# A change to a kernel

A Trainium2 kernel in raw Bass. Each change is traced through the code before it is run; then its result is given, and at the end why.

## The inputs

The reference program's inputs, by name, type and shape:

~~~text
x: float32 [16, 100, 256]
ctx_512: float32 [16, 361, 128]
L0_attn_W_charge: float32 [1, 256]
L0_attn_b_charge: float32 [1]
L0_attn_W_shell: float32 [64, 256]
L0_attn_b_shell: float32 [64]
L0_attn_omega: float32 [32, 64]
L0_attn_rff_bias: float32 [32]
L0_attn_W_combine: float32 [64, 320]
L0_attn_W_v: float32 [256, 256]
L0_attn_b_v: float32 [256]
L0_attn_W_out: float32 [256, 256]
L0_attn_b_out: float32 [256]
L0_attn_log_temp: float32 []
L0_xattn_Wq: float32 [256, 256]
L0_xattn_bq: float32 [256]
L0_xattn_Wk: float32 [128, 256]
L0_xattn_bk: float32 [256]
L0_xattn_Wv: float32 [128, 256]
L0_xattn_bv: float32 [256]
L0_ffn_ln1_scale: float32 [256]
L0_ffn_ln1_shift: float32 [256]
L0_ffn_wq: float32 [256, 256]
L0_ffn_wk: float32 [256, 256]
L0_ffn_wv: float32 [256, 256]
L0_ffn_wo: float32 [256, 256]
L0_ffn_bo: float32 [256]
L0_ffn_ln2_scale: float32 [256]
L0_ffn_ln2_shift: float32 [256]
L0_ffn_gate_w: float32 [256, 8]
L0_ffn_w1: float32 [8, 256, 512]
L0_ffn_w2: float32 [8, 256, 512]
L0_ffn_w3: float32 [8, 512, 256]
L1_attn_wq: float32 [256, 256]
L1_attn_wk: float32 [256, 256]
L1_attn_wv: float32 [256, 256]
L1_attn_wo: float32 [256, 256]
L1_attn_gq: float32 [256]
L1_attn_gk: float32 [256]
L1_attn_gv: float32 [256]
L1_attn_go: float32 [256]
L1_xattn_Wq: float32 [256, 256]
L1_xattn_bq: float32 [256]
L1_xattn_Wk: float32 [128, 256]
L1_xattn_bk: float32 [256]
L1_xattn_Wv: float32 [128, 256]
L1_xattn_bv: float32 [256]
L1_xattn_Wo: float32 [256, 256]
L1_xattn_bo: float32 [256]
L1_ffn_gate_w: float32 [8, 256]
L1_ffn_Wg: float32 [8, 256, 128]
L1_ffn_Wu: float32 [8, 256, 128]
L1_ffn_Wd: float32 [8, 128, 256]
L1_ffn_sWg: float32 [256, 128]
L1_ffn_sWu: float32 [256, 128]
L1_ffn_sWd: float32 [128, 256]
~~~

## The kernel

This version passes the check below. Parts that the changes do not touch are left out, as marked.

~~~python
import math
from contextlib import ExitStack
import numpy as np
import concourse.bass as bass
from concourse import mybir
ACT = mybir.ActivationFunctionType
ALU = mybir.AluOpType
F32 = mybir.dt.float32
BF16 = mybir.dt.bfloat16
AX = mybir.AxisListType.X
NSEQ, S, D = 16, 100, 256
NB = 4
NG = NSEQ // NB
NT = NB * S
HB, HT = NB // 2, NB * S // 2
P = 128
DC = D // P
LC, DX = 361, 128
KC = 3
KW = 121
LP = KC * KW
NH, HD = 16, 16
HC = NH // DC
SH, RF, ORD = 64, 32, 5
E0, HID0 = 8, 512
E1, HID1 = 9, 128
MC0 = HID0 // P
W0 = DC * HID0 * 2 + MC0 * D
EPS = 1e-5
EPS_RMS = 1e-6
MAGIC = 12582912.0
TWO_PI_HI = 6.28125
TWO_PI_LO = 2 * math.pi - TWO_PI_HI
NEG = -1e30
MAGS = [math.sqrt(abs((-1.0) ** m / math.factorial(m)) + 1e-10) for m in range(ORD)]
RFF_SCALE = math.sqrt(2.0 / (2 * RF)) * math.sqrt(math.exp(-0.5))
PHI_SCALE2 = (MAGS[0] * RFF_SCALE) ** 2
WCOLS = [("A_in", DC * 321), ("A_omega", P), ("A_comb", 320), ("A_out", DC * D),
# ... lines 39 to 46 left out
NW = _o
COLS = {"rb": 0, "half_pi": 1, "B_bq": 2, "C_s": 4, "C_b": 6, "D_s": 8, "D_b": 10, "F_bq": 12, "F_bk": 14,
        "log_temp": 16}
RCOLS = [("A_in", 321), ("A_out", D), ("B_v", D), ("C_o", D), ("F_v", D), ("F_o", D),
# ... lines 51 to 55 left out
NR = _o
CCOLS = [("ident", P), ("ones", P), ("decay", S), ("causal", S), ("head", HC), ("before", 64), ("mhalf", 8), ("eps", 4)]
# ... lines 58 to 61 left out
NCST = _o
VU = 2 * HC * P
NVU = 6
class Signal:
    def __init__(self, sem, stride, base=0, turns=1):
        self.sem, self.stride, self.base, self.turns = sem, stride, base, turns
    def at(self, it, k=1, half=0):
        return it * self.stride + (self.base + self.turns * (k - 1) + half + 1)
    def free(self, it, k=1):
        return it * self.stride + k
def in_turn(*streams):
    streams = list(streams)
    while streams:
        for st in list(streams):
            if next(st, "over") == "over":
                streams.remove(st)
def decoder(nc, x_d, ctxT_d, ctx_d, w_d, r_d, c_d, wq_d, e0_d, e1_d, out_d):
    with ExitStack() as ctx:
        def sb(name, shape, dt=F32):
            return ctx.enter_context(nc.sbuf_tensor(name, shape, dt))
        def sig(name, stride=1, base=0):
            return Signal(ctx.enter_context(nc.semaphore(name)), stride, base)
        ps = ctx.enter_context(nc.psum_tensor("ps", [P, 8, 512], F32))
        wt = sb("wt", [P, NW])
        rows = sb("rows", [P, NR])
        cst = sb("cst", [P, NCST])
        wtern = sb("wtern", [P, 4, DC, D], BF16)
        experts = sb("experts", [P, 2 * W0 + 768])
        xall = sb("xall", [S, NSEQ, D])
        hT_all = sb("hT_all", [P, DC, NG * NT])
        gates_all = sb("gates_all", [S, NSEQ, 8])
        spread = sb("spread", [P, NVU, VU])
        probs = sb("probs", [S, 2, 800])
        probsT = sb("probsT", [P, 2, 800])
        headbd = sb("headbd", [P, 2, HC, S])
        xin = sb("xin", [S, NB, D])
        x = sb("x", [S, NB, D])
        y = sb("y", [S, NB, D])
        xn = sb("xn", [S, NB, D])
        hT = sb("hT", [P, DC, NT])
        qT = sb("qT", [P, DC, NT])
        kT = sb("kT", [P, 2, DC * LC + 80])
        ctxT = sb("ctxT", [P, NB, LP])
        identb = sb("identb", [P, P], BF16)
        causalb = sb("causalb", [S, NB, S], BF16)
        small = sb("small", [P, 512])
        xqT = sb("xqT", [P, DC, NT], BF16)
        xq = sb("xq", [S, NB, D], BF16)
        keysT = kT[:].rearrange("p s n -> p (s n)")[:, 0:DC * NT].rearrange("p (c n) -> p c n", c=DC)
        def wv(name, chunks=None, rows_=P):
            o, n = WOFF[name]
            v = wt[0:rows_, o:o + n]
            return v.rearrange("p (c n) -> p c n", c=chunks) if chunks else v
        def col(name, c=0, p=P):
            o = WOFF["cols"][0] + COLS[name] + c
            return wt[0:p, o:o + 1]
        def row(name, p=S):
            o, n = ROFF[name]
            return rows[0:p, o:o + n]
        def cs(name, p=P):
            o, n = COFF[name]
            return cst[0:p, o:o + n]
        ident = cs("ident")
        identS = ident[0:S, 0:S]
        scr = spread[:, 2:6, :].rearrange("p u n -> p (u n)")
        a_in = scr[0:S, 0:NB * 321].rearrange("p (b n) -> p b n", b=NB)
        a_sqw = scr[0:S, 1300:1300 + NB * P].rearrange("p (b n) -> p b n", b=NB)
# ... lines 129 to 136 left out
        a_phiT = scr[0:SH, 7460:7860]
        ctxk = scr[0:KW, 4300:4300 + NB * KC * DX].rearrange("p (b c n) -> p b c n", b=NB, c=KC)
        b_e = scr[0:S, 5900:5900 + NB * LP].rearrange("p (b n) -> p b n", b=NB)
        b_eT = scr[0:KW, 0:NB * KC * S].rearrange("p (b n) -> p b n", b=NB)
        decay = scr[0:S, 7360:7460]
        c_v = scr[0:S, 0:NB * D].rearrange("p (b n) -> p b n", b=NB)
        hid = spread[:, 0:2, :].rearrange("p u n -> p (u n)")[:, 0:2 * MC0 * NT].rearrange(
            "p (s c n) -> p s c n", s=2, c=MC0)
        silu = spread[:, 4, 0:2 * NT].rearrange("p (s n) -> p s n", s=2)
        f_e = probs[:].rearrange("p s n -> p (s n)")[:, 0:4 * LP].rearrange("p (s i n) -> p s i n", s=2, i=2)
        f_eT = probsT[0:KW].rearrange("p s n -> p (s n)")[:, 0:4 * KC * S].rearrange(
            "p (s i n) -> p s i n", s=2, i=2)
        g_hid, g_act = probsT[:, :, 0:NT], probsT[:, :, NT:2 * NT]
        sm_o = [0]
        def smt(n, p=S, shape=None):
            v = small[0:p, sm_o[0]:sm_o[0] + n]
            sm_o[0] += n
            return v.rearrange("p (b n) -> p b n", b=shape) if shape else v
        stats = smt(NB * 6, shape=NB)
        mv = smt(NB * 2, shape=NB)
        var_e, r1, r2, t1 = smt(4), smt(4), smt(4), smt(4)
        a_ss, a_rn, a_q, a_nm, a_sum, a_rs = smt(4), smt(4), smt(4), smt(4), smt(4), smt(4)
        b_qbk, b_mx, b_nm, b_sum, b_rs = smt(4), smt(4), smt(4), smt(4), smt(4)
        h_nm = smt(32, shape=2)
        h_sum = smt(64, shape=NB)
        h_rs = smt(64, shape=NB)
        g_s, g_e, g_rank = smt(32, shape=NB), smt(32, shape=NB), smt(32, shape=NB)
        g_m, g_r = smt(4), smt(4)
        wsum, wscale, wrecip = smt(4, P), smt(4, P), smt(4, P)
        tempc = smt(4, P)
        q_am, q_sc, q_isc = smt(4), smt(4), smt(12, shape=3)
        bq4 = smt(2, P)
        assert sm_o[0] <= 512
        ld = {n: sig("ld_" + n) for n in ("wt", "rows", "cst", "wq", "x", "ctxT", "ctxk", "ctxT3", "e1", "out")}
        ld_e0 = [sig(f"ld_e0_{i}") for i in range(2)]
        prep_abs = sig("prep_abs")
        prep_sum = sig("prep_sum")
        prep_b = sig("prep_b")
        prep_t = sig("prep_t")
        prep_e = sig("prep_e")
        x_free = sig("x_free")
        tern_go = sig("tern_go")
        names = {}
        def stage(prefix, table):
            for n, per in table.items():
                names[prefix + n] = sig(prefix + n, per)
        def halves(name, per, phase1, phase3=""):
            sem = ctx.enter_context(nc.semaphore(name))
            base = 0
            for stages in (phase1, phase3):
                for i, p in enumerate(stages):
                    names[f"{p}_{name}"] = Signal(sem, 2 * per * len(stages), base + 2 * per * i, 2)
                base += 2 * per * NG * len(stages)
        def shared(name, per, phase1, phase3):
            sem = ctx.enter_context(nc.semaphore(name))
            names[f"{phase1}_{name}"] = Signal(sem, per)
            names[f"{phase3}_{name}"] = Signal(sem, per, per * NG)
# ... lines 194 to 212 left out
            halves(n, per, "", "E")
        for n, per in {"bd": 8, "vs": 4, "s": 8, "sub": 8, "e": 8, "pTp": 8, "pT": 8, "av": 8, "rs": 1}.items():
            shared(n, per, "C", "E")
        stage("F_", {"kvp": 20, "kv": 20, "bd": 8, "s": 32, "nm": 32, "e": 32, "pTp": 32,
                     "pT": 32, "av": 32, "o": 4, "rs": 1})
        stage("G_", {"h": 9, "act": 9, "hid": 9, "o": 9, "acc": 9})
        m_h = sig("m_h", 4 * 8)
        m_act = sig("m_act", 4 * 8)
        m_hid = sig("m_hid", 4 * 8, 2)
        m_out = sig("m_out", 8, 8)
        m_acc = sig("m_acc", 8, 2)
        def W(e, name, it, k=1, half=0):
            e.wait_ge(names[name].sem, names[name].at(it, k, half))
        def inc(ins, name):
            ins.then_inc(names[name].sem, 1)
        def bank(b, p=P, n=512, lo=0):
            return ps[0:p, b, lo:lo + n]
        def seqs(h):
            return range(HB * h, HB * (h + 1))
        def own(h):
            return slice(HB * h, HB * (h + 1))
        def tok(h):
            return slice(HT * h, HT * (h + 1))
        def norm_dve(e, pre, g, h, src, xn_out):
            for b in seqs(h):
# ... lines 238 to 248 left out
            return ins
        def norm_pool(e, pre, g, h, eps2=None, fold=False):
            o = own(h)
            yield
# ... lines 253 to 269 left out
        def part(b0, n=HT, p=P, chunks=DC):
            return ps[0:p, b0, 0:chunks * n].rearrange("p (c n) -> p c n", c=chunks)
        def toT_pe(e, pre, g, h, name, b0, src, ready):
            yield
            W(e, ready[0], g, ready[1], h)
            for c in range(DC):
                for i, b in enumerate(seqs(h)):
                    ins = e.transpose(part(b0)[:, c, i * S:(i + 1) * S], src[:, b, c * P:(c + 1) * P], identS)
            inc(ins, pre + name)
# ... lines 279 to 288 left out
        def projT_pe(e, h, w, src, b0, name):
            for m in range(DC):
                for c in range(DC):
                    ins = e.matmul(part(b0)[:, m, :], w[:, c, m * P:(m + 1) * P], src[:, c, tok(h)],
                                   start=(c == 0), stop=(c == DC - 1))
            inc(ins, name)
        def proj_pe(e, h, w, srcT, b0, name):
            for i, b in enumerate(seqs(h)):
                for c in range(DC):
                    ins = e.matmul(ps[0:S, b0, i * D:(i + 1) * D], srcT[:, c, b * S:(b + 1) * S], w[:, c, :],
                                   start=(c == 0), stop=(c == DC - 1))
            inc(ins, name)
        def tokens(b0, p=S):
            return ps[0:p, b0, 0:HB * D].rearrange("p (b n) -> p b n", b=HB)
        def pair(b0, p=S):
            return ps[0:p, b0:b0 + 2, :].rearrange("p a (b n) -> p (a b) n", b=2)
        def diag(unit, p):
            base = spread[0:p, unit, :]
            return bass.AP(tensor=base.tensor, offset=base.offset,
                           ap=[list(base.ap[0]), [HC * P, DC], [P + HD, HC], [1, HD]])
        def window(unit, p, c, h):
            return spread[0:p, unit, (c * HC + h) * P:(c * HC + h + 1) * P]
        def spread_recips_pool(e, pre, g, h):
            yield
            W(e, pre + "rs", g)
            o = own(h)
            inc(e.tensor_tensor(xn[:, o, :].rearrange("p b (h d) -> p b h d", d=HD),
                                h_rs[:, o, :].unsqueeze(3).broadcast_to([S, HB, NH, HD]),
                                cs("ones", S)[:, 0:1].unsqueeze(2).unsqueeze(3).broadcast_to([S, HB, NH, HD]),
                                ALU.mult), pre + "rx")
        def self_pe(e, pre, it):
            def scores(u):
                b, c = divmod(u, 2)
                W(e, pre + "bd", it, u + 1)
                if u >= 2:
                    W(e, pre + "sub", it, u - 1)
                for i in range(2):
                    o = bank(2 * (u % 2) + i, S, 4 * S)
                    e.matmul(o, qT[:, c, b * S:(b + 1) * S],
                             headbd[:, u % 2, 4 * i:4 * i + 4, :].rearrange("p h n -> p (h n)"),
                             start=True, stop=False)
                    ins = e.matmul(o, identb[0:S, 0:S], causalb[:].rearrange("p h n -> p (h n)"),
                                   start=False, stop=True)
                inc(ins, pre + "s")
            def turn(u):
                W(e, pre + "e", it, u + 1)
                if u >= 1:
                    W(e, pre + "pT", it, u)
                for h in range(HC):
                    ins = e.transpose(ps[0:S, 4 + h // 4, (h % 4) * S:(h % 4 + 1) * S],
                                      probs[:, u % 2, h * S:(h + 1) * S], identS)
                inc(ins, pre + "pTp")
            def values(u):
                b, c = divmod(u, 2)
                W(e, pre + "pT", it, u + 1)
                W(e, pre + "vs", it, b + 1)
                for h in range(HC):
                    ins = e.matmul(ps[:, 6 + c, b * S:(b + 1) * S], window(b % 2, S, c, h),
                                   probsT[0:S, u % 2, h * S:(h + 1) * S], start=(h == 0), stop=(h == HC - 1))
                inc(ins, pre + "av")
            for u in range(2 * NB + 2):
                if u < 2 * NB:
                    scores(u)
                if 1 <= u <= 2 * NB:
                    turn(u - 1)
                if u >= 2:
                    values(u - 2)
        def self_dve(e, pre, it):
            def shift(u):
                W(e, pre + "s", it, u + 1)
                sc = ps[0:S, 2 * (u % 2):2 * (u % 2) + 2, 0:4 * S].rearrange("p a (h n) -> p a h n", h=4)
                nm = h_nm[:, u % 2, 0:HC].rearrange("p (a h) -> p a h", a=2)
                e.tensor_reduce(nm, sc, AX, ALU.max)
                e.drain()
                if u >= 2:
                    W(e, pre + "pTp", it, u - 1)
                for i in range(2):
                    ins = e.tensor_tensor(
                        probs[:, u % 2, i * 4 * S:(i + 1) * 4 * S].rearrange("p (h n) -> p h n", h=4),
                        sc[:, i, :, :], nm[:, i, :].unsqueeze(2).broadcast_to([S, 4, S]), ALU.subtract)
                inc(ins, pre + "sub")
            def total(u):
                b, c = divmod(u, 2)
                W(e, pre + "e", it, u + 1)
                e.tensor_reduce(h_sum[:, b, c * HC:(c + 1) * HC],
                                probs[:, u % 2, :].rearrange("p (h n) -> p h n", h=HC), AX, ALU.add)
            for u in range(2 * NB + 1):
                if u < 2 * NB:
                    shift(u)
                if u >= 1:
                    total(u - 1)
            e.drain()
            inc(e.reciprocal(h_rs, h_sum), pre + "rs")
        def self_act(e, pre, it):
            def expo(u):
                W(e, pre + "sub", it, u + 1)
                inc(e.activation(probs[:, u % 2, :], probs[:, u % 2, :], ACT.Exp), pre + "e")
            def evac(u):
                W(e, pre + "pTp", it, u + 1)
                if u >= 2:
                    W(e, pre + "av", it, u - 1)
                ins = e.activation(probsT[0:S, u % 2, :].rearrange("p (a n) -> p a n", a=2),
                                   ps[0:S, 4:6, 0:4 * S], ACT.Copy)
                inc(ins, pre + "pT")
            for u in range(2 * NB + 1):
                if u < 2 * NB:
                    expo(u)
                if u >= 1:
                    evac(u - 1)
        def self_pool(e, pre, it, vsrc):
            for u in range(2 * NB):
                b, c = divmod(u, 2)
                if u == 0:
                    W(e, pre + "kT", it, 1, 1)
                if u >= 2:
                    W(e, pre + "s", it, u - 1)
                inc(e.tensor_tensor(headbd[:, u % 2],
                                    keysT[:, c, b * S:(b + 1) * S].unsqueeze(1).broadcast_to([P, HC, S]),
                                    cs("head").unsqueeze(2).broadcast_to([P, HC, S]), ALU.mult), pre + "bd")
                if c == 0:
                    if b == 0:
                        W(e, pre + "v", it, 1, 1)
                    if b >= 2:
                        W(e, pre + "av", it, 2 * (b - 1))
                    inc(e.tensor_tensor(diag(b % 2, S), vsrc[:, b, :].rearrange("p (c h d) -> p c h d", c=DC, h=HC),
                                        cs("ones", S)[:, 0:1].unsqueeze(2).unsqueeze(3).broadcast_to([S, DC, HC, HD]),
                                        ALU.mult), pre + "vs")
        def gate_pe(e, pre, g, h, w):
            yield
            W(e, pre + "hT", g, 1, h)
            for i, b in enumerate(seqs(h)):
                for c in range(DC):
                    ins = e.matmul(ps[0:S, 4 * h + 1, i * 8:(i + 1) * 8], hT[:, c, b * S:(b + 1) * S], w[:, c, :],
                                   start=(c == 0), stop=(c == DC - 1))
            inc(ins, pre + "gs")
        def gate_act(e, pre, g, h):
            yield
            W(e, pre + "gm", g, 1, h)
            inc(e.activation(g_e[:, own(h), :], g_e[:, own(h), :], ACT.Exp), pre + "ge")
# ... lines 428 to 476 left out
        def _(e):
            def load_group(g):
                e.dma_start(xin[:], x_d[g]).then_inc(ld["x"].sem, 16)
                e.dma_start(ctxT[:], ctxT_d[g]).then_inc(ld["ctxT"].sem, 16)
                e.dma_start(ctxk, ctx_d[g]).then_inc(ld["ctxk"].sem, 16)
            e.dma_start(xin[:], x_d[0]).then_inc(ld["x"].sem, 16)
            e.dma_start(cst[:], c_d).then_inc(ld["cst"].sem, 16)
            e.dma_start(wt[:], w_d).then_inc(ld["wt"].sem, 16)
            e.dma_start(rows[:], r_d).then_inc(ld["rows"].sem, 16)
            e.dma_start(ctxT[:], ctxT_d[0]).then_inc(ld["ctxT"].sem, 16)
            e.dma_start(ctxk, ctx_d[0]).then_inc(ld["ctxk"].sem, 16)
            e.dma_start(experts[:, 0:4 * DC * D], wq_d).then_inc(ld["wq"].sem, 16)
            with e.Fori(0, NG - 1) as g:
                W(e, "B_oTp", g, 1, 1)
                load_group(g + 1)
            e.wait_ge(tern_go.sem, 1)
            with e.Fori(0, E0 // 2) as ep:
                for s in range(2):
                    e.wait_ge(m_out.sem, m_out.free(ep, NG * (s + 1)))
                    e.dma_start(experts[:, s * W0:(s + 1) * W0], e0_d[2 * ep + s]).then_inc(ld_e0[s].sem, 16)
            W(e, "B_oTp", NG - 1, 1, 1)
            e.dma_start(ctxT[:], ctxT_d[0]).then_inc(ld["ctxT3"].sem, 16)
            e.wait_ge(m_out.sem, m_out.at(E0 // 2 - 1, 2 * NG))
            e.dma_start(experts[:, 0:E1 * 768], e1_d).then_inc(ld["e1"].sem, 16)
            e.sem_inc(x_free.sem, 1)
            with e.Fori(0, NG - 1) as g:
                W(e, "F_kvp", g, 5 * NB)
                e.dma_start(ctxT[:], ctxT_d[g + 1]).then_inc(ld["ctxT3"].sem, 16)
                W(e, "G_acc", g, E1)
                e.dma_start(out_d[g], x[:]).then_inc(ld["out"].sem, 16)
# ... lines 507 to 512 left out
        def _(e):
# ... lines 514 to 519 left out
            def before_c(g, h):
# ... lines 521 to 586 left out
                W(e, "B_kqT", g, 1, h)
                e.wait_ge(ld["ctxT"].sem, g * 16 + 16)
                for i, b in bs:
                    ins = e.matmul(bank(b0 + 1 + i, S, LC), hT[:, 0, b * S:(b + 1) * S], ctxT[:, b, 0:LC],
# ... lines 591 to 619 left out
            def after_c(g, h):
                b0 = 4 * h
                yield from toT_pe(e, "C_", g, h, "rTp", b0, xn, ("C_rx", 1))
                yield
                W(e, "C_yT", g, 1, h)
                proj_pe(e, h, wv("C_o", DC), qT, b0 + 1, "C_out")
                yield from toT_pe(e, "D_", g, h, "hTp", b0, xn, ("D_xn", 1))
                yield from gate_pe(e, "D_", g, h, wv("D_gate", DC))
            with e.Fori(0, NG) as g:
                in_turn(before_c(g, 0), before_c(g, 1))
                W(e, "C_v", g, 1, 1)
                W(e, "C_kT", g, 1, 1)
                W(e, "C_qT", g, 1, 1)
                self_pe(e, "C_", g)
                in_turn(after_c(g, 0), after_c(g, 1))
            W(e, "D_g", NG - 1, 1, 1)
            with e.Fori(0, E0 // 2) as ep:
                def up(s, m):
                    slot, gi = divmod(s, NG)
                    n = s * MC0 + m
                    if gi == 0 and m == 0:
                        e.wait_ge(ld_e0[slot].sem, ep * 16 + 16)
                    e.wait_ge(m_hid.sem, m_hid.free(ep, n + 1))
                    for i in range(2):
                        w = experts[:, slot * W0 + i * DC * HID0:slot * W0 + (i + 1) * DC * HID0].rearrange(
                            "p (c n) -> p c n", c=DC)
                        for c in range(DC):
                            ins = e.matmul(bank(2 * i + m % 2, n=NT), w[:, c, m * P:(m + 1) * P],
                                           hT_all[:, c, gi * NT:(gi + 1) * NT], start=(c == 0), stop=(c == DC - 1))
                    ins.then_inc(m_h.sem, 1)
                def down(s):
                    slot, gi = divmod(s, NG)
                    e.wait_ge(m_hid.sem, m_hid.at(ep, MC0 * (s + 1)))
                    e.wait_ge(m_acc.sem, m_acc.free(ep, s + 1))
                    w = experts[:, slot * W0 + 2 * DC * HID0:(slot + 1) * W0].rearrange("p (c n) -> p c n", c=MC0)
                    for b in range(NB):
                        for c in range(MC0):
                            ins = e.matmul(ps[0:S, 4 + 2 * (s % 2) + b // 2, (b % 2) * D:(b % 2 + 1) * D],
                                           hid[:, s % 2, c, b * S:(b + 1) * S], w[:, c, :],
                                           start=(c == 0), stop=(c == MC0 - 1))
                    ins.then_inc(m_out.sem, 1)
                for s in range(2 * NG):
                    up(s, 0)
                    up(s, 1)
                    if s >= 1:
                        down(s - 1)
                    up(s, 2)
                    up(s, 3)
                down(2 * NG - 1)
            e.wait_ge(m_acc.sem, m_acc.at(E0 // 2 - 1, 8))
            def ternT_pe(g, h, j):
                yield
                W(e, "E_xq", g, j + 1, h)
                pb = ps[:, 4 * h, :].bitcast(BF16)
                for c in range(DC):
                    for i, b in enumerate(seqs(h)):
                        ins = e.transpose(pb[:, c * HT + i * S:c * HT + (i + 1) * S], xq[:, b, c * P:(c + 1) * P],
                                          identb[0:S, 0:S])
                inc(ins, "E_xqTp")
                yield
                W(e, "E_xqT", g, j + 1, h)
            def before_e(g, h):
                b0 = 4 * h
                for j in range(3):
                    yield from ternT_pe(g, h, j)
                    if j < 2:
                        projT_pe(e, h, wtern[:, j], xqT, b0 + 1, "E_qTp" if j == 0 else "E_kTp")
                        W(e, "E_bc", g, j + 1, h)
                        for i, b in enumerate(seqs(h)):
                            ins = e.matmul(ps[:, b0 + 2, i * S:(i + 1) * S], cs("ones", S), y[:, b, 0:S],
                                           start=True, stop=True)
                        inc(ins, "E_bcp")
                        if j == 0:
# ... lines 693 to 815 left out
        def _(e):
# ... lines 817 to 825 left out
            def before_c(g, h):
                b0, t, o = 4 * h, tok(h), own(h)
                yield from toT_act(e, "A_", g, h, "hTp", "hT", b0, hT)
                yield
                W(e, "A_in", g, 1, h)
                inc(e.activation(a_q[:, o], a_in[:, o, SH], ACT.Tanh), "A_q")
                yield
                W(e, "A_shTp", g, 1, h)
                inc(e.activation(a_shT[:, t], bank(b0, SH, HT), ACT.Copy), "A_shT")
                yield
                W(e, "A_ang", g, 1, h)
                inc(e.activation(a_trig[:, t], a_ang[:, t], ACT.Sin), "A_trig")
                yield
                W(e, "A_phiTp", g, 1, h)
                inc(e.activation(a_phiT[:, t], bank(b0, SH, HT), ACT.Copy), "A_phiT")
                yield
                W(e, "A_nm", g, 1, h)
                for b in seqs(h):
                    ins = e.activation(a_lg[:, b, :], a_lg[:, b, :], ACT.Exp, bias=a_nm[:, b:b + 1],
                                       accum_out=a_sum[:, b:b + 1])
                inc(ins, "A_e")
                yield
                W(e, "A_pTp", g, 1, h)
                inc(e.activation(probsT[0:S, 0, t], bank(b0, S, HT), ACT.Copy), "A_pT")
                yield
                W(e, "A_oTp", g, 1, h)
                inc(e.activation(qT[:, :, t], part(b0 + 1), ACT.Copy), "A_oT")
                yield from toT_act(e, "B_", g, h, "hTp", "hT", b0, hT)
                yield
                W(e, "B_qTp", g, 1, h)
                for m in range(DC):
                    ins = e.activation(qT[:, m, t], part(b0 + 1)[:, m, :], ACT.Identity, bias=col("B_bq", m))
                inc(ins, "B_qT")
                yield
                W(e, "B_kqTp", g, 1, h)
                inc(e.activation(hT[:, 0, t], bank(b0 + 2, n=HT), ACT.Copy), "B_kqT")
                yield
                W(e, "B_nm", g, 1, h)
                for i, b in enumerate(seqs(h)):
                    ins = e.activation(b_e[:, b, 0:LC], bank(b0 + 1 + i, S, LC), ACT.Exp, bias=b_nm[:, b:b + 1],
                                       accum_out=b_sum[:, b:b + 1])
                inc(ins, "B_e")
                yield
                W(e, "B_pTp", g, 1, h)
                for i, b in enumerate(seqs(h)):
                    ins = e.activation(b_eT[:, b, :], bank(b0 + 3 * i, KW, KC * S), ACT.Copy)
                inc(ins, "B_pT")
                yield
                W(e, "B_oTp", g, 1, h)
                inc(e.activation(hT[:, 1, t], bank(b0 + 1, n=HT), ACT.Copy), "B_oT")
                yield from toT_act(e, "C_", g, h, "hTp", "hT", b0, hT, "C_s", "C_b")
                yield
                W(e, "C_kTp", g, 1, h)
                inc(e.activation(keysT[:, :, t], part(b0 + 2), ACT.Copy), "C_kT")
                yield
                W(e, "C_qTp", g, 1, h)
                inc(e.activation(qT[:, :, t], part(b0 + 3), ACT.Copy, scale=HD ** -0.5), "C_qT")
            def after_c(g, h):
                yield from toT_act(e, "C_", g, h, "rTp", "rT", 4 * h, hT)
                yield from toT_act(e, "D_", g, h, "hTp", "hT", 4 * h, hT, "D_s", "D_b")
                yield from gate_act(e, "D_", g, h)
            with e.Fori(0, NG) as g:
                in_turn(before_c(g, 0), before_c(g, 1))
                self_act(e, "C_", g)
                in_turn(after_c(g, 0), after_c(g, 1))
            with e.Fori(0, E0 // 2) as ep:
                for n in range(2 * NG * MC0):
                    e.wait_ge(m_h.sem, m_h.at(ep, n + 1))
                    e.wait_ge(m_hid.sem, m_hid.free(ep, n + 1))
                    e.activation(silu[:, n % 2, :], bank(n % 2, n=NT), ACT.Silu).then_inc(m_act.sem, 1)
            def tern_act(g, h, j):
                yield
                W(e, "E_xqTp", g, j + 1, h)
                inc(e.activation(xqT[:, :, tok(h)],
                                 ps[:, 4 * h, :].bitcast(BF16)[:, 0:DC * HT].rearrange("p (c n) -> p c n", c=DC),
                                 ACT.Copy), "E_xqT")
            def before_e(g, h):
                for j in range(3):
                    yield from tern_act(g, h, j)
                    if j < 2:
                        yield
                        W(e, "E_bcp", g, j + 1, h)
                        inc(e.activation(hT[:, j, tok(h)], bank(4 * h + 2, n=HT), ACT.Copy,
                                         scale=wscale[:, j:j + 1]), "E_sc")
            def after_e(g, h):
# ... lines 911 to 919 left out
            def after_f(g, h):
                yield from toT_act(e, "F_", g, h, "rTp", "rT", 4 * h, keysT)
                yield from toT_act(e, "G_", g, h, "hTp", "hT", 4 * h, hT)
                yield from gate_act(e, "G_", g, h)
# ... lines 924 to 927 left out
                def key_evac(b, i):
                    W(e, "F_kvp", g, 5 * b + i + 1)
                    inc(e.activation(kT[:, b % 2, i * LC:(i + 1) * LC], bank(7, n=LC), ACT.Identity,
                                     bias=col("F_bk", i)), "F_kv")
# ... lines 932 to 960 left out
        def _(e):
# ... lines 962 to 966 left out
            def add_bias(dst, src, name, h):
                return e.tensor_tensor(dst[:, own(h), :], src[:, own(h), :], bcast(name), ALU.add)
            def before_c(g, h):
                yield from norm_pool(e, "A_", g, h)
                inc(add_bias(x, xin, "A_out", h), "A_xb")
                yield
                W(e, "A_ss", g, 1, h)
                inc(e.tensor_tensor(a_rn[:, own(h)], a_ss[:, own(h)], cs("mhalf", S)[:, 0:HB], ALU.pow), "A_rn")
                yield from norm_pool(e, "B_", g, h)
                yield
                W(e, "B_xn", g, 1, h)
                inc(add_bias(x, x, "B_v", h), "B_xb")
                yield from norm_pool(e, "C_", g, h, eps2=EPS)
                yield
                W(e, "C_xn", g, 1, h)
                inc(add_bias(y, y, "C_o", h), "C_xb")
            def after_c(g, h):
                yield from spread_recips_pool(e, "C_", g, h)
                yield from norm_pool(e, "D_", g, h)
            with e.Fori(0, NG) as g:
                in_turn(before_c(g, 0), before_c(g, 1))
                self_pool(e, "C_", g, c_v)
                in_turn(after_c(g, 0), after_c(g, 1))
            e.wait_ge(m_acc.sem, m_acc.at(E0 // 2 - 1, 2 * NG))
            for u in range(NVU):
                e.memset(spread[:, u, :], 0.0)
            e.drain()
            def before_e(g, h):
                yield from norm_pool(e, "E_", g, h, eps2=EPS_RMS, fold=True)
            def after_e(g, h):
                yield from spread_recips_pool(e, "E_", g, h)
# ... lines 998 to 1004 left out
            def after_f(g, h):
                yield from spread_recips_pool(e, "F_", g, h)
                yield from norm_pool(e, "G_", g, h)
            with e.Fori(0, NG) as g:
                in_turn(before_e(g, 0), before_e(g, 1))
                self_pool(e, "E_", g, y)
# ... lines 1011 to 1023 left out
        def _(e):
# ... lines 1025 to 1031 left out
            wq4 = experts[:, 0:4 * DC * D].rearrange("p (j n) -> p j n", j=4)
            e.tensor_reduce(wsum, wq4, AX, ALU.add, apply_absolute_value=True).then_inc(prep_abs.sem, 1)
            lt = col("log_temp")
            e.tensor_scalar(tempc[:, 0:1], lt, -1.0, None, ALU.mult)
# ... lines 1036 to 1065 left out
            def add_out(dst, b0, h):
                e.tensor_tensor(dst[:, own(h), :], tokens(b0), dst[:, own(h), :], ALU.add)
                e.drain()
# ... lines 1069 to 1167 left out
            def after_c(g, h):
                b0, t, o = 4 * h, tok(h), own(h)
                yield
                W(e, "C_rT", g, 1, h)
                inc(e.tensor_tensor(qT[:, :, t], ps[:, 6:8, t], hT[:, :, t], ALU.mult), "C_yT")
                yield
                W(e, "C_out", g, 1, h)
                W(e, "C_xb", g, 1, h)
                add_out(y, b0 + 1, h)
                inc((yield from norm_dve(e, "D_", g, h, y, xn)), "D_xn")
                e.tensor_tensor(xall[:, bass.ds(g * NB + HB * h, HB), :], x[:, o, :], y[:, o, :], ALU.add)
                e.drain()
                yield
                W(e, "D_hT", g, 1, h)
                for c in range(DC):
                    e.tensor_scalar(hT_all[:, c, bass.ds(g * NT + HT * h, HT)], hT[:, c, t], 1.0, None, ALU.mult)
                yield from gate_dve(e, "D_", g, h, False, gates_all[:, bass.ds(g * NB + HB * h, HB), :])
            with e.Fori(0, NG) as g:
                in_turn(before_c(g, 0), before_c(g, 1))
                self_dve(e, "C_", g)
                in_turn(after_c(g, 0), after_c(g, 1))
            gpair = g_rank.rearrange("p b n -> p (b n)").rearrange("p (q s) -> p q s", s=2)
            with e.Fori(0, E0 // 2) as ep:
                e.tensor_scalar(gpair, gates_all[:, :, bass.ds(2 * ep, 2)], 1.0, None, ALU.mult)
                e.drain()
                def acc(s):
                    slot, gi = divmod(s, NG)
                    e.wait_ge(m_out.sem, m_out.at(ep, s + 1))
                    for b in range(NB):
                        q = gi * NB + b
                        ins = e.scalar_tensor_tensor(
                            xall[:, q, :], ps[0:S, 4 + 2 * (s % 2) + b // 2, (b % 2) * D:(b % 2 + 1) * D],
                            gpair[:, q, slot:slot + 1], xall[:, q, :], ALU.mult, ALU.add)
                    ins.then_inc(m_acc.sem, 1)
                for s in range(2 * NG):
                    for m in range(MC0):
                        n = s * MC0 + m
                        e.wait_ge(m_act.sem, m_act.at(ep, n + 1))
                        if m == 0:
                            e.wait_ge(m_out.sem, m_out.at(ep, s - 1))
                        e.tensor_tensor(hid[:, s % 2, m, :], bank(2 + n % 2, n=NT), silu[:, n % 2, :],
                                        ALU.mult).then_inc(m_hid.sem, 1)
                        if m == 1 and s >= 1:
                            acc(s - 1)
                acc(2 * NG - 1)
                e.drain()
            tq = xin
            def quantise(j, g, h):
                o = own(h)
                am, sc = q_am[:, o], q_sc[:, o]
                e.drain()
                e.tensor_reduce(am, tq[:, o, :], AX, ALU.max, apply_absolute_value=True)
                e.drain()
                e.tensor_scalar(am, am, 1e-5, None, ALU.max)
                e.drain()
                e.reciprocal(sc, am)
                e.tensor_scalar(q_isc[:, min(j, 2), o], am, 1.0 / 127.0, None, ALU.mult)
                e.drain()
                e.tensor_scalar(sc, sc, 127.0, None, ALU.mult)
                e.drain()
                for b in seqs(h):
                    e.tensor_scalar(tq[:, b, :], tq[:, b, :], q_sc[:, b:b + 1], MAGIC, ALU.mult, ALU.add)
                e.drain()
                if j >= 1:
                    W(e, "E_xqTp", g, j, h)
                inc(e.tensor_scalar(xq[:, o, :], tq[:, o, :], MAGIC, 127.0, ALU.subtract, ALU.min), "E_xq")
            def before_e(g, h):
                b0, t, o = 4 * h, tok(h), own(h)
# ... lines 1236 to 1306 left out
                def value_evac(b, k):
                    W(e, "F_kvp", g, 5 * b + DC + k + 1)
                    inc(e.tensor_tensor(diag(3 * (b % 2) + k, KW),
                                        bank(7, KW, D).rearrange("p (c h d) -> p c h d", c=DC, h=HC),
                                        row("F_v", KW).rearrange("p (c h d) -> p c h d", c=DC, h=HC), ALU.add), "F_kv")
# ... lines 1312 to 1352 left out
def kernel(**inputs):
# ... lines 1354 to 1357 left out
    def chunks(w):
        return np.ascontiguousarray(w.reshape(-1, P, w.shape[1]).transpose(1, 0, 2)).reshape(P, -1)
    wt = np.zeros((P, NW), f32)
    def put(name, v):
        o, n = WOFF[name]
        wt[:v.shape[0], o:o + n] = v
# ... lines 1364 to 1381 left out
    def putcol(name, v):
        o = WOFF["cols"][0] + COLS[name]
        wt[:v.shape[0], o:o + v.shape[1]] = v
# ... lines 1385 to 1397 left out
    def putc(name, v):
        o, n = COFF[name]
        cst[:v.shape[0], o:o + n] = v
# ... lines 1401 to 1425 left out
    aps = [nc.dram_tensor(n, v.shape, F32, kind="ExternalInput").ap() for n, v in arrays.items()]
    out = nc.dram_tensor("out_0", (NG, S, NB, D), F32, kind="ExternalOutput").ap()
# ... lines 1428 to 1431 left out
~~~

## The check

Each version is built for the chip and then run in the instruction-level simulator with its race detector on. The run must end, and the outputs must be finite and agree with the reference within bounds. A version can fail by a data race, a semaphore race, a deadlock, NaN or inf, wrong values, a read of memory that it has not written, or a refusal by the build. The simulator fills memory that was never written with NaN and refuses most reads of bytes that still belong to an earlier tile.

## Change 1, to the kernel above

~~~diff
--- before.py
+++ after.py
@@ -6,6 +6,7 @@
 ACT = mybir.ActivationFunctionType
 ALU = mybir.AluOpType
 F32 = mybir.dt.float32
+F32R = mybir.dt.float32r
 BF16 = mybir.dt.bfloat16
 AX = mybir.AxisListType.X
 NSEQ, S, D = 16, 100, 256
@@ -26,6 +27,8 @@
 E1, HID1 = 9, 128
 MC0 = HID0 // P
 W0 = DC * HID0 * 2 + MC0 * D
+NPIECE = 3 * MC0
+WP = W0 // NPIECE
 EPS = 1e-5
 EPS_RMS = 1e-6
 MAGIC = 12582912.0
@@ -86,10 +89,16 @@
         rows = sb("rows", [P, NR])
         cst = sb("cst", [P, NCST])
         wtern = sb("wtern", [P, 4, DC, D], BF16)
+        experts_start = -(-nc.sbuf_base // 32) * 32
         experts = sb("experts", [P, 2 * W0 + 768])
         xall = sb("xall", [S, NSEQ, D])
         hT_all = sb("hT_all", [P, DC, NG * NT])
         gates_all = sb("gates_all", [S, NSEQ, 8])
+        identb = sb("identb", [P, P], BF16)
+        causalb = sb("causalb", [S, NB, S], BF16)
+        small = sb("small", [P, 512])
+        ctxT = sb("ctxT", [P, NB, LP])
+        work_start = -(-nc.sbuf_base // 32) * 32
         spread = sb("spread", [P, NVU, VU])
         probs = sb("probs", [S, 2, 800])
         probsT = sb("probsT", [P, 2, 800])
@@ -101,12 +110,24 @@
         hT = sb("hT", [P, DC, NT])
         qT = sb("qT", [P, DC, NT])
         kT = sb("kT", [P, 2, DC * LC + 80])
-        ctxT = sb("ctxT", [P, NB, LP])
-        identb = sb("identb", [P, P], BF16)
-        causalb = sb("causalb", [S, NB, S], BF16)
-        small = sb("small", [P, 512])
         xqT = sb("xqT", [P, DC, NT], BF16)
         xq = sb("xq", [S, NB, D], BF16)
+        place = [work_start]
+        def over(name, shape, dt):
+            t = nc.alloc_sbuf_tensor_at(name, shape, dt, offset=place[0])
+            place[0] += 4 * int(np.prod(shape[1:]))
+            assert place[0] <= nc.sbuf_base
+            return t
+        x_hi = over("x_hi", [P, DC, NG * NT], F32R)
+        x_lo = over("x_lo", [P, DC, NG * NT], F32R)
+        w_hi = over("w_hi", [P, 2, W0], F32R)
+        hid_hi = over("hid_hi", [P, 2, MC0, NT], F32R)
+        hid_lo = over("hid_lo", [P, 2, MC0, NT], F32R)
+        hid = over("hid", [P, 2, NT], F32)
+        silu = over("silu", [P, 2, NT], F32)
+        gate_b = over("gate_b", [P, 2, NG, NT], F32)
+        gated = over("gated", [P, DC, NT], F32)
+        w_lo = nc.alloc_sbuf_tensor_at("w_lo", [P, 2, W0], F32R, offset=experts_start)
         keysT = kT[:].rearrange("p s n -> p (s n)")[:, 0:DC * NT].rearrange("p (c n) -> p c n", c=DC)
         def wv(name, chunks=None, rows_=P):
             o, n = WOFF[name]
@@ -140,9 +161,6 @@
         b_eT = scr[0:KW, 0:NB * KC * S].rearrange("p (b n) -> p b n", b=NB)
         decay = scr[0:S, 7360:7460]
         c_v = scr[0:S, 0:NB * D].rearrange("p (b n) -> p b n", b=NB)
-        hid = spread[:, 0:2, :].rearrange("p u n -> p (u n)")[:, 0:2 * MC0 * NT].rearrange(
-            "p (s c n) -> p s c n", s=2, c=MC0)
-        silu = spread[:, 4, 0:2 * NT].rearrange("p (s n) -> p s n", s=2)
         f_e = probs[:].rearrange("p s n -> p (s n)")[:, 0:4 * LP].rearrange("p (s i n) -> p s i n", s=2, i=2)
         f_eT = probsT[0:KW].rearrange("p s n -> p (s n)")[:, 0:4 * KC * S].rearrange(
             "p (s i n) -> p s i n", s=2, i=2)
@@ -167,6 +185,7 @@
         q_am, q_sc, q_isc = smt(4), smt(4), smt(12, shape=3)
         bq4 = smt(2, P)
         assert sm_o[0] <= 512
+        gpair = g_rank.rearrange("p b n -> p (b n)").rearrange("p (s q) -> p s q", s=2)
         ld = {n: sig("ld_" + n) for n in ("wt", "rows", "cst", "wq", "x", "ctxT", "ctxk", "ctxT3", "e1", "out")}
         ld_e0 = [sig(f"ld_e0_{i}") for i in range(2)]
         prep_abs = sig("prep_abs")
@@ -216,11 +235,19 @@
         stage("F_", {"kvp": 20, "kv": 20, "bd": 8, "s": 32, "nm": 32, "e": 32, "pTp": 32,
                      "pT": 32, "av": 32, "o": 4, "rs": 1})
         stage("G_", {"h": 9, "act": 9, "hid": 9, "o": 9, "acc": 9})
-        m_h = sig("m_h", 4 * 8)
-        m_act = sig("m_act", 4 * 8)
-        m_hid = sig("m_hid", 4 * 8, 2)
-        m_out = sig("m_out", 8, 8)
-        m_acc = sig("m_acc", 8, 2)
+        m_x = sig("m_x")
+        m_whi = sig("m_whi", 2 * NPIECE)
+        m_wlo = sig("m_wlo", 2 * NPIECE)
+        m_gr = sig("m_gr")
+        m_gp = sig("m_gp", 2)
+        m_gb = sig("m_gb", 2)
+        m_h = sig("m_h", 2 * NG * MC0)
+        m_act = sig("m_act", 2 * NG * MC0)
+        m_hid = sig("m_hid", 2 * NG * MC0, 2)
+        m_lo = sig("m_lo", 2 * NG * MC0)
+        m_out = sig("m_out", 2 * NG, 2 * NG)
+        m_acc = sig("m_acc", 2 * NG, 2)
+        m_back = sig("m_back")
         def W(e, name, it, k=1, half=0):
             e.wait_ge(names[name].sem, names[name].at(it, k, half))
         def inc(ins, name):
@@ -632,41 +659,67 @@
                 W(e, "C_qT", g, 1, 1)
                 self_pe(e, "C_", g)
                 in_turn(after_c(g, 0), after_c(g, 1))
-            W(e, "D_g", NG - 1, 1, 1)
-            with e.Fori(0, E0 // 2) as ep:
-                def up(s, m):
-                    slot, gi = divmod(s, NG)
-                    n = s * MC0 + m
-                    if gi == 0 and m == 0:
-                        e.wait_ge(ld_e0[slot].sem, ep * 16 + 16)
-                    e.wait_ge(m_hid.sem, m_hid.free(ep, n + 1))
-                    for i in range(2):
-                        w = experts[:, slot * W0 + i * DC * HID0:slot * W0 + (i + 1) * DC * HID0].rearrange(
-                            "p (c n) -> p c n", c=DC)
-                        for c in range(DC):
-                            ins = e.matmul(bank(2 * i + m % 2, n=NT), w[:, c, m * P:(m + 1) * P],
-                                           hT_all[:, c, gi * NT:(gi + 1) * NT], start=(c == 0), stop=(c == DC - 1))
-                    ins.then_inc(m_h.sem, 1)
-                def down(s):
-                    slot, gi = divmod(s, NG)
-                    e.wait_ge(m_hid.sem, m_hid.at(ep, MC0 * (s + 1)))
-                    e.wait_ge(m_acc.sem, m_acc.free(ep, s + 1))
-                    w = experts[:, slot * W0 + 2 * DC * HID0:(slot + 1) * W0].rearrange("p (c n) -> p c n", c=MC0)
-                    for b in range(NB):
-                        for c in range(MC0):
-                            ins = e.matmul(ps[0:S, 4 + 2 * (s % 2) + b // 2, (b % 2) * D:(b % 2 + 1) * D],
-                                           hid[:, s % 2, c, b * S:(b + 1) * S], w[:, c, :],
-                                           start=(c == 0), stop=(c == MC0 - 1))
-                    ins.then_inc(m_out.sem, 1)
+            def product(out, w, rhs_hi, rhs_lo, start, stop):
+                wh, wl = w
+                e.matmul(out, wh, rhs_hi, start=start, stop=False)
+                e.matmul(out, wh, rhs_lo, start=False, stop=False)
+                return e.matmul(out, wl, rhs_hi, start=False, stop=stop)
+            def weights(slot, o):
+                return w_hi[:, slot, o:o + P], w_lo[:, slot, o:o + P]
+            def up(ep, s, m):
+                slot, gi = divmod(s, NG)
+                t = slice(gi * NT, (gi + 1) * NT)
+                if gi == 0 and m == 0:
+                    e.wait_ge(m_wlo.sem, m_wlo.at(ep, NPIECE * (slot + 1)))
+                if slot == 0 and m == 0:
+                    e.wait_ge(m_x.sem, gi + 1)
+                e.wait_ge(m_hid.sem, m_hid.free(ep, s * MC0 + m + 1))
+                for i in range(2):
+                    for c in range(DC):
+                        ins = product(bank(2 * i + m % 2, n=NT), weights(slot, (i * DC + c) * HID0 + m * P),
+                                      x_hi[:, c, t], x_lo[:, c, t], c == 0, c == DC - 1)
+                ins.then_inc(m_h.sem, 1)
+            def spread_gates(ep, slot):
+                if slot == 0:
+                    e.wait_ge(m_gr.sem, ep + 1)
+                e.wait_ge(m_acc.sem, m_acc.free(ep, NG * slot + 2))
+                for q in range(NSEQ):
+                    ins = e.matmul(ps[:, 4 + q // NB, (q % NB) * S:(q % NB + 1) * S],
+                                   gpair[:, slot, q:q + 1].broadcast_to([S, P]), identS, start=True, stop=True)
+                ins.then_inc(m_gp.sem, 1)
+            def down(ep, s):
+                slot, gi = divmod(s, NG)
+                e.wait_ge(m_lo.sem, m_lo.at(ep, MC0 * (s + 1)))
+                if gi == 0:
+                    e.wait_ge(m_gb.sem, m_gb.at(ep, slot + 1))
+                e.wait_ge(m_acc.sem, m_acc.free(ep, s + 1))
+                for m in range(DC):
+                    for c in range(MC0):
+                        ins = product(bank(4 + 2 * (s % 2) + m, n=NT),
+                                      weights(slot, 2 * DC * HID0 + c * D + m * P),
+                                      hid_hi[:, s % 2, c, :], hid_lo[:, s % 2, c, :], c == 0, c == MC0 - 1)
+                ins.then_inc(m_out.sem, 1)
+            def experts_pe(ep):
                 for s in range(2 * NG):
-                    up(s, 0)
-                    up(s, 1)
+                    up(ep, s, 0)
+                    up(ep, s, 1)
                     if s >= 1:
-                        down(s - 1)
-                    up(s, 2)
-                    up(s, 3)
-                down(2 * NG - 1)
-            e.wait_ge(m_acc.sem, m_acc.at(E0 // 2 - 1, 8))
+                        down(ep, s - 1)
+                    up(ep, s, 2)
+                    up(ep, s, 3)
+                    if s % NG == 0:
+                        spread_gates(ep, s // NG)
+                down(ep, 2 * NG - 1)
+            with e.Fori(0, E0 // 2 - 1) as ep:
+                experts_pe(ep)
+            experts_pe(E0 // 2 - 1)
+            e.wait_ge(m_acc.sem, m_acc.at(E0 // 2 - 1, 2 * NG))
+            for q in range(NSEQ):
+                for c in range(DC):
+                    ins = e.transpose(ps[0:S, q // 2, (q % 2) * D + c * P:(q % 2) * D + (c + 1) * P],
+                                      hT_all[:, c, q * S:(q + 1) * S], ident)
+                if q % 2:
+                    ins.then_inc(m_back.sem, 1)
             def ternT_pe(g, h, j):
                 yield
                 W(e, "E_xq", g, j + 1, h)
@@ -888,11 +941,30 @@
                 in_turn(before_c(g, 0), before_c(g, 1))
                 self_act(e, "C_", g)
                 in_turn(after_c(g, 0), after_c(g, 1))
-            with e.Fori(0, E0 // 2) as ep:
+            def split_hi(slot, k):
+                e.activation(w_hi[:, slot, k * WP:(k + 1) * WP], experts[:, slot * W0 + k * WP:slot * W0 + (k + 1) * WP],
+                             ACT.Copy).then_inc(m_whi.sem, 1)
+            def experts_act(ep, last=False):
                 for n in range(2 * NG * MC0):
+                    slot, k = divmod(n, NG * MC0)
                     e.wait_ge(m_h.sem, m_h.at(ep, n + 1))
                     e.wait_ge(m_hid.sem, m_hid.free(ep, n + 1))
                     e.activation(silu[:, n % 2, :], bank(n % 2, n=NT), ACT.Silu).then_inc(m_act.sem, 1)
+                    if k == MC0:
+                        e.wait_ge(m_gp.sem, m_gp.at(ep, slot + 1))
+                        e.activation(gate_b[:, slot], ps[:, 4:8, 0:NT], ACT.Copy).then_inc(m_gb.sem, 1)
+                    k -= NG * MC0 - NPIECE
+                    if k >= 0 and not (last and slot == 1):
+                        if k == 0:
+                            e.wait_ge(ld_e0[1 - slot].sem, (ep + slot) * 16 + 16)
+                        split_hi(1 - slot, k)
+            W(e, "D_g", NG - 1, 1, 1)
+            e.wait_ge(ld_e0[0].sem, 16)
+            for k in range(NPIECE):
+                split_hi(0, k)
+            with e.Fori(0, E0 // 2 - 1) as ep:
+                experts_act(ep)
+            experts_act(E0 // 2 - 1, True)
             def tern_act(g, h, j):
                 yield
                 W(e, "E_xqTp", g, j + 1, h)
@@ -987,6 +1059,26 @@
                 in_turn(before_c(g, 0), before_c(g, 1))
                 self_pool(e, "C_", g, c_v)
                 in_turn(after_c(g, 0), after_c(g, 1))
+            def split_lo(ep, slot, k, n):
+                raw = experts[:, slot * W0 + k * WP:slot * W0 + (k + 1) * WP]
+                e.wait_ge(m_whi.sem, m_whi.at(ep, n))
+                e.tensor_tensor(w_lo[:, slot, k * WP:(k + 1) * WP], raw, w_hi[:, slot, k * WP:(k + 1) * WP],
+                                ALU.subtract).then_inc(m_wlo.sem, 1)
+            def experts_pool(ep, last=False):
+                for n in range(2 * NG * MC0):
+                    s, m = divmod(n, MC0)
+                    slot, k = divmod(n, NG * MC0)
+                    e.wait_ge(m_hid.sem, m_hid.at(ep, n + 1))
+                    e.tensor_tensor(hid_lo[:, s % 2, m, :], hid[:, n % 2, :], hid_hi[:, s % 2, m, :],
+                                    ALU.subtract).then_inc(m_lo.sem, 1)
+                    k -= NG * MC0 - NPIECE
+                    if k >= 0 and not (last and slot == 1):
+                        split_lo(ep, 1 - slot, k, NPIECE * (slot + 1) + k + 1)
+            for k in range(NPIECE):
+                split_lo(0, 0, k, k + 1)
+            with e.Fori(0, E0 // 2 - 1) as ep:
+                experts_pool(ep)
+            experts_pool(E0 // 2 - 1, True)
             e.wait_ge(m_acc.sem, m_acc.at(E0 // 2 - 1, 2 * NG))
             for u in range(NVU):
                 e.memset(spread[:, u, :], 0.0)
@@ -1186,31 +1278,50 @@
                 in_turn(before_c(g, 0), before_c(g, 1))
                 self_dve(e, "C_", g)
                 in_turn(after_c(g, 0), after_c(g, 1))
-            gpair = g_rank.rearrange("p b n -> p (b n)").rearrange("p (q s) -> p q s", s=2)
-            with e.Fori(0, E0 // 2) as ep:
-                e.tensor_scalar(gpair, gates_all[:, :, bass.ds(2 * ep, 2)], 1.0, None, ALU.mult)
-                e.drain()
-                def acc(s):
-                    slot, gi = divmod(s, NG)
-                    e.wait_ge(m_out.sem, m_out.at(ep, s + 1))
-                    for b in range(NB):
-                        q = gi * NB + b
-                        ins = e.scalar_tensor_tensor(
-                            xall[:, q, :], ps[0:S, 4 + 2 * (s % 2) + b // 2, (b % 2) * D:(b % 2 + 1) * D],
-                            gpair[:, q, slot:slot + 1], xall[:, q, :], ALU.mult, ALU.add)
-                    ins.then_inc(m_acc.sem, 1)
+            for gi in range(NG):
+                t = slice(gi * NT, (gi + 1) * NT)
+                e.tensor_scalar(x_hi[:, :, t], hT_all[:, :, t], 1.0, None, ALU.mult)
+                e.drain()
+                e.tensor_tensor(x_lo[:, :, t], hT_all[:, :, t], x_hi[:, :, t], ALU.subtract).then_inc(m_x.sem, 1)
+            e.drain()
+            e.memset(hT_all[:], 0.0)
+            def acc(ep, s):
+                slot, gi = divmod(s, NG)
+                total = hT_all[:, :, gi * NT:(gi + 1) * NT]
+                e.wait_ge(m_out.sem, m_out.at(ep, s + 1))
+                e.tensor_tensor(gated[:], ps[:, 4 + 2 * (s % 2):6 + 2 * (s % 2), 0:NT],
+                                gate_b[:, slot, gi, :].unsqueeze(1).broadcast_to([P, DC, NT]),
+                                ALU.mult).then_inc(m_acc.sem, 1)
+                e.drain()
+                e.tensor_tensor(total, total, gated[:], ALU.add)
+            def experts_dve(ep):
+                for slot in range(2):
+                    ins = e.tensor_scalar(gpair[:, slot, :], gates_all[:, :, bass.ds(2 * ep + slot, 1)].rearrange(
+                        "p q o -> p (q o)"), 1.0, None, ALU.mult)
+                ins.then_inc(m_gr.sem, 1)
                 for s in range(2 * NG):
                     for m in range(MC0):
                         n = s * MC0 + m
                         e.wait_ge(m_act.sem, m_act.at(ep, n + 1))
                         if m == 0:
                             e.wait_ge(m_out.sem, m_out.at(ep, s - 1))
-                        e.tensor_tensor(hid[:, s % 2, m, :], bank(2 + n % 2, n=NT), silu[:, n % 2, :],
+                        if n >= 2:
+                            e.wait_ge(m_lo.sem, m_lo.at(ep, n - 1))
+                        e.tensor_tensor(hid[:, n % 2, :], bank(2 + n % 2, n=NT), silu[:, n % 2, :], ALU.mult)
+                        e.tensor_tensor(hid_hi[:, s % 2, m, :], bank(2 + n % 2, n=NT), silu[:, n % 2, :],
                                         ALU.mult).then_inc(m_hid.sem, 1)
                         if m == 1 and s >= 1:
-                            acc(s - 1)
-                acc(2 * NG - 1)
-                e.drain()
+                            acc(ep, s - 1)
+                acc(ep, 2 * NG - 1)
+                e.drain()
+            with e.Fori(0, E0 // 2 - 1) as ep:
+                experts_dve(ep)
+            experts_dve(E0 // 2 - 1)
+            for i in range(NSEQ // 2):
+                e.wait_ge(m_back.sem, i + 1)
+                e.tensor_tensor(xall[:, 2 * i:2 * i + 2, :], ps[0:S, i, :].rearrange("p (b n) -> p b n", b=2),
+                                xall[:, 2 * i:2 * i + 2, :], ALU.add)
+            e.drain()
             tq = xin
             def quantise(j, g, h):
                 o = own(h)
~~~

### Trace

1. The diff, hunk by hunk.
 - Constants: `F32R`, `NPIECE = 12`, `WP = 3072 / 12 = 256`.
 - Allocation: `identb`, `causalb`, `small`, `ctxT` move ahead of `work_start`. The `over` tensors (`x_hi` to `gated`) overlay the work region and `w_lo` overlays `experts`. The old `hid`, `silu` views go.
 - `gpair` moves up, as [S, 2, 16] inside `small`.
 - Semaphores: `m_x, m_whi, m_wlo, m_gr, m_gp, m_gb, m_lo, m_back` are new.
 - PE: three-product up/down, `spread_gates` (banks 4-7), `down` into transposed output, then transposes of `hT_all` into banks 0-7.
 - ACT: `split_hi`, `gate_b` copies.
 - Pool: `split_lo`, `hid_lo`.
 - DVE: `x_hi`/`x_lo`, memset of `hT_all`, `acc` into `hT_all`, two hidden products, final add into `xall`.

2. Space. `x_hi`, `x_lo`, `hid_hi`, `hid_lo`, `gate_b` take 12800 bytes each, 64000. `w_hi` takes 24576; `hid`, `silu`, `gated` take 3200 each. The sum is 98176. The work region is 49152 (spread) + 19200 (probs, probsT, headbd) + 16384 (xin, x, y, xn) + 6400 (hT, qT) + 6416 (kT) + 1600 + 2048 = 101200. The assertion holds, and no new bytes beyond alignment are asked for.

3. Overlay entry. Could ACT write `w_hi` over spread or probs still in use? It waits `W(e, "D_g", NG - 1, 1, 1)`, the end of the last gate, by which time the C scores, values and D norm have fed it. DVE writes `x_hi` over spread after its own last gate, and it has waited `C_out`, issued on PE after the window reads; matmuls complete in program order per the Trainium skill's page on TensorE. The PE's removed `D_g` wait is replaced by `m_wlo.at(0, 12)`, which follows `m_whi`, which follows ACT's `D_g`. Where `D_g` is incremented inside `gate_dve` is left out.

4. Weight pieces. Initially `m_whi` and `m_wlo` reach 12. In ep 0, slot 0, n=4..15, ACT and Pool split slot 1: `m_whi.at(0, 12 + k + 1)` is 13..24. Slot 1, n=20..31, splits slot 0 for ep 1: 25..36. PE needs 12, 24, then `m_wlo.at(1, 12)` = 36. These agree. The last ep skips its slot-1 splits. `w_lo` equals `raw - w_hi` at the same bytes, after ACT's read of them.

5. Is `w_hi[0]` overwritten under PE? ACT at n=20 waits `ld_e0[0]` at 32 for ep 0. That DMA waits `m_out.free(1, 4)` = 12. With the base of 8 that means down(0..3) are complete, and slot 0 has no later reader. Does this deadlock? down(3) is issued after up(4,1), n=17, needing `m_lo` 16; ACT blocks only after n=20. It closes.

6. Hidden tiles. At n=2 DVE waits `m_lo.at(ep, 1)`, so Pool has finished n=0 before `hid[:, 0]` is rewritten. At n=0 of ep 1 no such wait exists, but `acc(ep, 7)` waited for down(7), which waited `m_lo` at 32. `hid_hi[s % 2]` is guarded by `m_out.at(ep, s - 1)`: s=2 needs down(0). Pool's write of `hid_lo` follows through `m_hid`. The increment sits on the second product, and DVE is FIFO, so `hid` is covered too.

7. Gate broadcast. `gpair[:, slot, q:q+1].broadcast_to([S, P])` against `identS` yields the gate of token n on each partition, matching `gate_b[:, slot, gi]`. Slot 0 at ep 1 waits `m_acc` >= 10, all eight accs. Slot 1 at ep 0 waits 6, accs 0..3, so bank 6/7 of down(3) is read. ACT copies at n=4 and n=20, after `m_gp`; down(0) and down(4) wait `m_gb`. No cycle: spread for slot 1 follows up(4,3), and DVE reaches acc(3) right after n=17. The reuse of `gate_b` is covered by the same `m_acc` wait.

8. Operands. Pool's new operands are all SBUF. The DVE products have one PSUM input. The f32r tiles are written under their f32r names before the matmuls. `gates_all[...]` with a size-1 `o` is merged by `rearrange`; stride 8 with a unit dimension describes a legal 16-element pattern, though how the builder merges it is not printed. The Trainium skill does not say more about float32r matmul operand rules.

9. DVE's `hT_all`. `x_lo` reads it, `e.drain()` follows, then memset. Each `acc` drains before the total add, so the first add sees the zeros. `gated` is rewritten only after the earlier add: `acc` waits on `m_out`, and `down` had waited on `m_lo`, behind a hidden product that DVE issued after that add. PE no longer reads `hT_all` in the expert loop; it reads `x_hi`, `x_lo` behind `m_x` >= gi + 1.

10. The way back. PE's last guard is `e.wait_ge(m_acc.sem, m_acc.at(E0 // 2 - 1, 2 * NG))` = 24 + 2 + 8 = 34. What meets 34? In `acc(3, 7)` the increment hangs on the multiply into `gated`: `ALU.mult).then_inc(m_acc.sem, 1)`. After it come `e.drain()` and `e.tensor_tensor(total, total, gated[:], ALU.add)`, with no increment. For s=7, gi=3, total is `hT_all[:, :, 1200:1600]`.

11. PE then runs q=0..15, reading `hT_all[:, c, q * S:(q + 1) * S]`. Groups 0..2 were added before the multiply of acc(7) on the in-order DVE, with the drain of acc(7) after the last of them; the add of acc(6) precedes the multiply whose completion gives the increment. For q=12..15, columns 1200..1599 are those the add of acc(7) writes. Is there another edge? `m_back` runs PE to DVE, the wrong direction; DVE's trailing `e.drain()` signals nobody; no other wait stands between PE's wait and q=12. So the read and the write of those columns are unordered. Twenty-four transposes come before q=12, which may give right values by timing, but nothing orders them.

12. Remaining places. Pool's memset of spread after 34 touches `x_hi`, `x_lo` and part of `w_hi`, whose readers ended with down(7). The e1 DMA waits `m_out` 40, all downs. The final `xall` adds wait `m_back` i + 1 per bank, and PSUM banks 6/7 are past acc(7)'s multiply when PE overwrites them. These close.

13. Weighing. The semaphore arithmetic and overlays hold. The one fault found is that `m_acc` signals the gated multiply and PE takes it as the end of the accumulation into `hT_all`. That missing order is present on every schedule, so a race detector should report a race between DVE's last add and the transposes of group 3. A smaller doubt is builder treatment of the unit-dimension rearrange and f32r, which would strike earlier. The forecast is a data race.

Verdict before the run: it fails with a data race (chance of passing: 6 in 100).

### Result

The version failed with a data race.

~~~text
RaceCondition: Single-core race (core 0)
READ(hT_all) without proper synchronization with prior op WRITE(hT_all) which is DVE instruction #1114, but this READ is only synchronized with DVE instructions through #1113.
Prior Instruction I-6052 : DVE TensorTensor out=[dt.float32@hT_all_set+1200:[[3200, 128], [1600, 2], [1, 400]]] in=[dt.float32@hT_all_set+1200:[[3200, 128], [1600, 2], [1, 400]], dt.float32@gated_57_set:[[800, 128], [1, 800]]] op=AluOpType.add 
Current Instruction I-2119 :  PE Matmult out=[dt.float32@ps_set+3072:[[4096, 100], [1, 128]]] in=[dt.float32@cst_set:[[540, 128], [1, 128]], dt.float32@hT_all_set+1200:[[3200, 128], [1, 100]]] start_tensor_calc=True stop_tensor_calc=True is_transpose=True tile_size=(128, 128) tile_position=(0, 0) 
~~~

## Trying a fix

Steps 10 and 11 found this. The message's PE read at `hT_all` column 1200 is the transpose for q=12, c=0; DVE #1114 is the final `total` add, while `m_acc` at 34 covers only #1113. The increment must sit on that add.

~~~diff
--- before.py
+++ after.py
@@ -1292,7 +1292,7 @@
                 e.tensor_tensor(gated[:], ps[:, 4 + 2 * (s % 2):6 + 2 * (s % 2), 0:NT],
                                 gate_b[:, slot, gi, :].unsqueeze(1).broadcast_to([P, DC, NT]),
-                                ALU.mult).then_inc(m_acc.sem, 1)
-                e.drain()
-                e.tensor_tensor(total, total, gated[:], ALU.add)
+                                ALU.mult)
+                e.drain()
+                e.tensor_tensor(total, total, gated[:], ALU.add).then_inc(m_acc.sem, 1)
             def experts_dve(ep):
                 for slot in range(2):
~~~

The count stays one per `acc`, so 34 now means that the last add into `hT_all` has completed. Bank reuse remains safe, because the add follows the multiply and a drain. The add waits on nothing from PE, so the later increment closes no cycle, and no space changes. The remaining risk is a second fault in the return to `xall` or in phase 3 over the overlaid region, which the race hid. A pass is likely. Chance of passing: 84 in 100.

The patched version passed the check.

The pass confirms that `m_acc` on the add orders the last sum before PE's transposes and that the later count closes no cycle (the patched version was not run on a chip). The fault is cured, but with more order than needed: `down` and `spread_gates`, which need only the product read out of PSUM, now also wait for the SBUF add. A separate semaphore on the last add, awaited before the transposes, would keep that early release.

## Why change 1 failed

The deciding rule is from the Trainium skill: engines run in parallel unless a semaphore orders them, and an increment fires when its own instruction completes. A chip has the same missing order, so stale sums may be read; the 24 transposes issued before q = 12 might hide it (not run). In the passing kernel `m_acc` sat on the `scalar_tensor_tensor` that updated `xall` itself, and PE did not read that sum through this wait.

The trace in hindsight. The forecast was right, and steps 10 and 11 decided it. Recounted, these hold: 98176 bytes against 101200, weight counts 24 and 36, the gate wait of 10, and 24 earlier transposes. In step 11 the "drain of acc(7)" adds nothing, since it comes after the instruction that carries the increment; in-order VectorE is what covers groups 0 to 2.

Step 3 rested partly on the left-out `gate_dve`, and step 8 left the `rearrange` and float32r rules open. The patched version keeps those lines and the overlays and passed, so the check accepts them; that settles nothing about the chip.

To carry over. When a change splits one accumulating instruction into a product that frees PSUM and a later add into SBUF, check that any other engine reading the sum waits on an increment carried by the add, or by an instruction that completes after it, not by the product.
